# A change to a kernel

A Trainium2 kernel in raw Bass. Each change is traced through the code before it is run; then its result is given, and at the end why.

## The inputs

From the reference program:

~~~python
kernel_name = 'mk_adaln_attn_ffn_d4_seqx_r8_a2a9c1'
~~~

The reference program's inputs, by name, type and shape:

~~~text
x: float32 [4, 256, 256]
fside_BxSxS_0: float32 [4, 256, 256]
cond_512: float32 [4, 64]
L0_cond_w: float32 [256]
L0_cond_u: float32 [256]
L0_attn_w_qkv: float32 [256, 768]
L0_attn_b_qkv: float32 [768]
L0_attn_w_out: float32 [256, 256]
L0_attn_b_out: float32 [256]
L0_cond2_w: float32 [256]
L0_cond2_u: float32 [256]
L0_ffn_gate_w: float32 [16, 256]
L0_ffn_w13: float32 [16, 352, 256]
L0_ffn_w2: float32 [16, 256, 176]
L0_ffn_sw13: float32 [704, 256]
L0_ffn_sw2: float32 [256, 352]
L1_cond_w: float32 [256]
L1_cond_u: float32 [256]
L1_attn_key: float32 [2, 256, 256]
L1_attn_value: float32 [2, 256, 256]
L1_attn_Wqkv: float32 [768, 256]
L1_attn_Wproj: float32 [256, 256]
L1_attn_bproj: float32 [256]
L1_cond2_w: float32 [256]
L1_cond2_u: float32 [256]
L1_ffn_router_w: float32 [8, 256]
L1_ffn_gate_w: float32 [8, 176, 256]
L1_ffn_up_w: float32 [8, 176, 256]
L1_ffn_down_w: float32 [8, 256, 176]
L2_cond_w: float32 [256]
L2_cond_u: float32 [256]
L2_attn_A: float32 [256, 64]
L2_attn_B: float32 [256, 64]
L2_attn_C_w: float32 [256, 256]
L2_attn_C_b: float32 [256]
L2_attn_D_w: float32 [256, 256]
L2_attn_D_b: float32 [256]
L2_attn_log_delta: float32 [256]
L2_cond2_w: float32 [256]
L2_cond2_u: float32 [256]
L2_ffn_w_gate: float32 [1024, 256]
L2_ffn_w_up: float32 [1024, 256]
L2_ffn_w_down: float32 [256, 1024]
L2_ffn_ln_weight: float32 [1024]
L3_cond_w: float32 [256]
L3_cond_u: float32 [256]
L3_attn_Wq: float32 [256, 512]
L3_attn_Wk: float32 [256, 256]
L3_attn_Wv: float32 [256, 256]
L3_attn_Wo: float32 [512, 256]
L3_cond2_w: float32 [256]
L3_cond2_u: float32 [256]
L3_ffn_Wg: float32 [8, 256, 256]
L3_ffn_Wu: float32 [8, 256, 256]
L3_ffn_Wd: float32 [8, 256, 256]
L3_ffn_Ga: float32 [2, 256, 64]
L3_ffn_Gb: float32 [2, 64, 256]
L3_ffn_Ua: float32 [2, 256, 64]
L3_ffn_Ub: float32 [2, 64, 256]
L3_ffn_Da: float32 [2, 256, 64]
L3_ffn_Db: float32 [2, 64, 256]
L3_ffn_Wr: float32 [256, 8]
L3_ffn_temperature: float32 [1]
~~~

## The kernel

This version passes the check below. Parts that the changes do not touch are left out, as marked.

~~~python
from contextlib import ExitStack
import numpy as np
import concourse.bass as bass
from concourse import mybir
F32 = mybir.dt.float32
F32R = mybir.dt.float32r
BF16 = mybir.dt.bfloat16
ALU = mybir.AluOpType
ACT = mybir.ActivationFunctionType
AX = mybir.AxisListType
P = 128
B, T, C = 4, 256, 256
N = B * T
KC = C // P
HALF = N // 2
HEADS, SLOT = 16, 32
GROUPS = HEADS * SLOT // P
# ... lines 18 to 34 left out
def build(nc, io, out):
    ctx = ExitStack()
    with ctx:
# ... lines 38 to 41 left out
        banks = ctx.enter_context(nc.psum_tensor("bank", [P, 8, 512], F32))
        bank = [banks[:, i, :] for i in range(8)]
# ... lines 44 to 111 left out
        qk = c_rows[:, :, :].rearrange("p a (b t) -> p (a b) t", t=T)
# ... lines 113 to 158 left out
        def scan_dve(dve, back, ch, o):
# ... lines 160 to 167 left out
            if o:
                y = wkv_y[:, ch, :, :].rearrange("p a b -> p (a b)")
                src = y if back else keyed[:, ch, b, :, :].rearrange("p a b -> p (a b)")
# ... lines 171 to 195 left out
        def inv_act(act, o):
            den, n = wkv_y[:, :, 1, :], 2 * by_ln(o)
            act.wait_ge(wkv_den, o + 1)
            act.activation(den, den, ACT.Relu, bias=floor_c[:, 0:1]).then_inc(wkv_inv, 1)
            act.wait_ge(wkv_inv, inv_at(o) + 1)
            act.wait_ge(wkv_ev, o + 1)
            act.activation(wkv_e[:, :, :], den, ACT.Ln, bias=floor_c[:, 1:2]).then_inc(wkv_ln, 1)
            act.wait_ge(wkv_ln, n - 1)
            act.activation(wkv_e[:, :, :], wkv_e[:, :, :], ACT.Exp, scale=-1.0).then_inc(wkv_ln, 1)
# ... lines 205 to 227 left out
        def scale_act(act, ch, o):
            n, b = UNITS[o]
            act.wait_ge(wkv_fwd, 2 * o + ch + 1)
            y = wkv_y[:, ch, :, 0:T - 1]
            act.activation(y, y, ACT.Identity, scale=keep[:, ch, n * B + b:n * B + b + 1]).then_inc(wkv_scaled, 1)
# ... lines 233 to 240 left out
        def exp_act(act, o):
            n, b = UNITS[o]
            if by_ln(o):
                if o:
                    act.wait_ge(g_done, o)
            else:
                act.wait_ge(wkv_ev, o)
            if o:
                act.wait_ge(setup_a, (6, 7, 9, 10)[b])
                for ch in range(KC):
                    last = side_exp_act(act, wkv_e[:, ch, :], ch, n, b)
            else:
                for ch in range(KC):
                    last = act.activation(wkv_e[:, ch, :], side[:, ch, b * T:b * T + T], ACT.Exp, bias=wu[:, 1, ch, n:n + 1])
            last.then_inc(wkv_exp, 1)
        def sum_pool(pool, o):
            pool.wait_ge(wkv_ev, o + 1)
            pool.tensor_tensor(wkv_num[:, :, :], wkv_num[:, :, :], wkv_y[:, :, 0, :], ALU.add).then_inc(wkv_summed, 1)
# ... lines 259 to 310 left out
        def setup_pool(pool):
# ... lines 312 to 335 left out
            for g in range(GROUPS):
                pool.memset(sum_cols[:, g, g::GROUPS], 1.0).then_inc(const_p, 1)
                split = sum_rows[:, g, :].rearrange("p (j d) -> p j d", d=SLOT)
                pool.affine_select(out=split, in_=split, compare_op=ALU.not_equal, fill=1.0, base=-g,
                                   pattern=[[-SLOT, P // SLOT], [0, SLOT]], channel_multiplier=1).then_inc(const_p, 1)
                split = sum_pick[:, g, g::GROUPS].rearrange("p (j i) -> p j i", j=P // SLOT)
                pool.affine_select(out=split, in_=split, compare_op=ALU.not_equal, fill=1.0, base=-16,
                                   pattern=[[-SLOT, P // SLOT], [0, SLOT // GROUPS]], channel_multiplier=1).then_inc(const_p, 1)
# ... lines 344 to 413 left out
        def setup_dve(dve):
# ... lines 415 to 444 left out
            dve.memset(v_sb[:, :, 16::SLOT], 1.0).then_inc(slot_v, 1)
            dve.tensor_reduce(slot_one[:, :], ident[:, 16::SLOT], AX.X, ALU.add).then_inc(slot_v, 1)
# ... lines 447 to 488 left out
        n_copied = sem("n_copied")
# ... lines 490 to 492 left out
        n_v_ready = sem("n_v_ready")
        n_scores = sem("n_scores")
        n_maxed = sem("n_maxed")
        n_turned = sem("n_turned")
        n_added = sem("n_added")
        n_scores_t = sem("n_scores_t")
# ... lines 499 to 503 left out
        n_inv = sem("n_inv")
        n_spread = sem("n_spread")
        n_normed = sem("n_normed")
        n_out = sem("n_out")
# ... lines 508 to 514 stand in the diff
                self.x_ready, self.x_value = x_ready, x_value
                self.first, self.causal = first, causal
                self.W = 384 if causal else 512
                self.p_t = [prob_mem[:, 4 * self.W * i:4 * self.W * i + 4 * self.W].rearrange("p (j k) -> p j k", j=4) for i in range(2)]
                self.keys = ((0, 0, 0), (1, P if causal else 0, T))
                self.queries = ((0, 0, P if causal else T), (1, P if causal else T, T))
                self.maxes = act_s[:, 0, :].rearrange("p (i h c) -> p i h c", i=2, h=2)
                self.inv = act_s[:, 1, 0:T]
                self.tanh = work[:, 2:4, :] if causal else prob_mem[:, 0:2 * N].rearrange("p (k t) -> p k t", k=KC)
            def mixed(self, b):
                return attn_t if self.causal else work[:, b, :].rearrange("p (g t) -> p g t", t=T)
            def proj_pe(self, pe, b, n):
                f = self.first + b
                if n == 0:
# ... lines 529 to 548 stand in the diff
                                       w_attn[:, kc, 2 * GROUPS * P:ATTN_COLS], start=(kc == 0), stop=(kc == KC - 1))
# ... lines 550 to 598 stand in the diff
                if self.causal:
                    pe.wait_ge(n_masked, 4 * f + g + 1)
                else:
                    pe.wait_ge(n_exp, 4 * f + g + 1)
                if g == 0:
                    pe.wait_ge(n_v_ready, f + 1)
# ... lines 605 to 607 left out
                for k, q0, at in self.keys:
                    for j in range(4):
                        v0 = (4 * g + j) * SLOT
                        mm = pe.matmul(bank[6][SLOT * j:SLOT * j + SLOT, g % 2 * T + q0:g % 2 * T + T], v_sb[:, k, v0:v0 + SLOT],
                                       p[:, j, at:at + T - q0], start=(k == 0), stop=(k == 1), tile_position=(0, SLOT * j))
                mm.then_inc(n_mixed, 1)
# ... lines 614 to 620 stand in the diff
            def spread_bank(self, b, half):
                return bank[6] if half and b + 1 == B else bank[7]
            def spread_pe(self, pe, b, half):
                f = self.first + b
                pe.wait_ge(n_inv, f + 1)
                if half and b + 1 < B:
                    pe.wait_ge(n_added, 4 * f + 7)
# ... lines 628 to 632 left out
            def out_pe(self, pe, b):
                if b == 0:
                    pe.wait_ge(attn_w["L0_out"], 16)
                pe.wait_ge(n_normed, 2 * b + 2)
                for m in range(KC):
                    for ch in range(GROUPS):
                        mm = pe.matmul(self.out_at(b, m), w_out[:, ch, m * P:m * P + P], attn_t[:, ch, :],
                                       start=(ch == 0), stop=(ch == GROUPS - 1))
                mm.then_inc(n_out, 1)
            def tanh_act(self, act):
                if not self.causal:
                    for half in range(2):
                        act.wait_ge(self.x_ready, self.x_value + 2 * half)
                        tok = slice(half * HALF, half * HALF + HALF)
                        act.activation(self.tanh[:, :, tok], x[:, :, tok], ACT.Tanh, scale=0.5).then_inc(n_tanh, 1)
                    act.preload_act_table_set("natural_log_exp_and_others")
            def inputs(self, b):
                return hb if self.causal else G[:, G_SLOT[self.gate], :, b * T:b * T + T]
            def heads_act(self, act, b, n):
                if self.causal:
                    return
                f, pair = self.first + b, self.PAIRS[n]
                act.wait_ge(n_proj, 4 * f + n + 1)
                if n < 2 and b:
# ... lines 657 to 663 stand in the diff
                    a = act.activation(dst, src.rearrange("p (g t) -> p g t", g=2), ACT.Identity, bias=slot_one[:, 0:1])
                a.then_inc(n_copied, 1)
            def exp_act(self, act, b, g):
                i = 4 * (self.first + b) + g
                act.wait_ge(n_scores_t, i + 1)
                if i >= 2:
                    act.wait_ge(n_mixed, i - 1)
                act.activation(self.p_t[g % 2], banks[:, 2:6, 0:self.W], ACT.Exp).then_inc(n_exp, 1)
            def ctx_act(self, act, b, half):
                f = self.first + b
                act.wait_ge(n_mixed, 4 * f + 2 * half + 2)
                if half == 0 and b and self.causal:
                    act.wait_ge(n_out, f)
                act.activation(self.mixed(b)[:, 2 * half:2 * half + 2, :], bank[6].rearrange("p (g t) -> p g t", g=2), ACT.Copy)\
                   .then_inc(n_ctx, 1)
            def scale_act(self, act, b, i, ch):
                if i < len(self.units[b]):
                    scale_act(act, ch, self.units[b][i])
            def units_exp_act(self, act, b, i):
                if i < len(self.units[b]):
                    exp_act(act, self.units[b][i])
            def inv_act(self, act, b, i):
                if i < len(self.units[b]):
                    decay_act(act, self.units[b][i] + 1)
                    inv_act(act, self.units[b][i])
            def scan_dve(self, dve, b, i, back, ch):
                if i < len(self.units[b]):
                    scan_dve(dve, back, ch, self.units[b][i])
# ... lines 692 to 697 left out
            def gate_dve(self, dve, b):
                g = G[:, G_SLOT[self.gate], :, b * T:b * T + T]
                dve.wait_ge(n_tanh, self.first // 2 + b // 2 + 1)
                dve.wait_ge(g_done, UNITS.index((self.gate, b)) + 1)
                if self.causal and b:
                    dve.wait_ge(n_vproj, b)
                dve.scalar_tensor_tensor(out=hb[:, :, :] if self.causal else g, in0=self.tanh[:, :, b * T:b * T + T], scalar=1.0,
                                         in1=g, op0=ALU.add, op1=ALU.mult).then_inc(n_gated, 1)
            def values_dve(self, dve, b):
                f = self.first + b
                dve.wait_ge(n_vproj, f + 1)
                if f:
                    dve.wait_ge(n_mixed, 4 * f)
                dst = v_sb[:, :, :].rearrange("p t (h s) -> p t h s", s=SLOT)[:, :, :, 0:16]
                src = bank[7].rearrange("p (t h e) -> p t h e", t=2, e=16)
                if self.causal:
                    for tt in range(2):
                        v = dve.tensor_tensor(dst[:, tt], src[:, tt], bias_v[:, :].rearrange("p (h e) -> p h e", e=16), ALU.add)
                else:
                    for tt in range(2):
                        v = dve.tensor_copy(dst[:, tt], src[:, tt])
                v.then_inc(n_v_ready, 1)
            def rope_dve(self, dve, b, n):
                if not self.causal:
                    return
                pair = self.PAIRS[n]
# ... lines 724 to 730 stand in the diff
                                                 in1=turn_tab[:, pair // 2, :], op0=ALU.add, op1=ALU.mult)
                r.then_inc(n_copied, 1)
            def turn_weights_pool(self, pool):
                pool.wait_ge(attn_w["L0"], 16)
                w = [w_attn[:, kc, 0:2 * GROUPS * P].rearrange("p (h s) -> p h s", s=SLOT) for kc in range(KC)]
# ... lines 736 to 744 left out
            def tables_dve(self, dve):
# ... lines 746 to 750 left out
                rows = ([0] * 21 + [16] * 8 + [0] * 3, [0] * 17 + [21] * 4 + [0] * 4 + [21] * 4 + [0] * 3)
                sines = work[:, 1, 0:2 * T].rearrange("p (i t) -> p i t", i=2)
                dve.wait_ge(slot_v, 3)
                dve.stream_shuffle(turn_rows[:, 0:1], slot_one[:, :], rows[0]).then_inc(n_tab, 1)
                for i in range(2):
                    dve.stream_shuffle(turn_bias[:, i, :], bias_attn[:, i * GROUPS:i * GROUPS + GROUPS], bias[i]).then_inc(n_tab, 1)
# ... lines 757 to 759 left out
                dve.stream_shuffle(turn_rows[:, 1:2], turn_rows[:, 0:1], rows[1]).then_inc(n_tab, 1)
# ... lines 761 to 767 left out
            def max_dve(self, dve, b, p):
                f, g = self.first + b, p // 2
# ... lines 770 to 773 left out
                to = self.maxes[:, g % 2, :, SLOT * j + 16:SLOT * j + 64:SLOT]
                if self.causal:
                    for q, at, keys in self.queries:
                        r = dve.tensor_reduce(to[:, q, :], banks[:, 0:2, at:at + keys], AX.X, ALU.max, negate=True)
                else:
                    r = dve.tensor_reduce(to.rearrange("p h i -> p i h"), banks[:, 0:2, :].rearrange("p i (h k) -> p i h k", h=2),
                                          AX.X, ALU.max, negate=True)
                r.then_inc(n_maxed, 1)
            def add_dve(self, dve, b, g):
                dve.wait_ge(n_turned, 4 * (self.first + b) + g + 1)
                q = qk[:, g, :]
                dve.tensor_tensor(q, bank[7][:, 0:T], q, ALU.add).then_inc(n_added, 1)
            def inv_dve(self, dve, b):
                dve.wait_ge(n_sums, self.first + b + 1)
                dve.reciprocal(self.inv, bank[7][:, 0:T]).then_inc(n_inv, 1)
            def norm_dve(self, dve, b, half):
                dve.wait_ge(n_spread, 2 * (self.first + b) + half + 1)
                m = self.mixed(b)[:, 2 * half:2 * half + 2, :]
                dve.tensor_tensor(m, self.spread_bank(b, half).rearrange("p (g t) -> p g t", g=2), m, ALU.mult).then_inc(n_normed, 1)
            def tail_dve(self, dve, b):
                dve.wait_ge(n_out, self.first + b + 1)
# ... lines 795 to 799 left out
            def mask_pool(self, pool, b, g):
                if not self.causal:
                    return
                pool.wait_ge(n_exp, 4 * b + g + 1)
                for at in (0, 2 * P):
                    p = self.p_t[g % 2][:, :, at:at + P]
                    m = pool.affine_select(out=p, in_=p, compare_op=ALU.is_ge, fill=0.0, base=0,
                                           pattern=[[0, 4], [1, P]], channel_multiplier=-1)
                m.then_inc(n_masked, 1)
            def pool(self, pool):
                if not self.causal:
                    pool.wait_ge(self.x_ready, self.x_value)
# ... lines 812 to 828 stand in the diff
        class CausalAttention(SoftmaxAttention):
            def pe(self, pe):
                pe.wait_ge(attn_w[self.name], 16)
                pe.wait_ge(const_p, CONSTS)
                pe.wait_ge(w_turned, 12)
                pe.wait_ge(n_zeroed, 1)
# ... lines 835 to 876 stand in the diff
                self.sums_pe(pe, B - 1)
                F0.gate_pe(pe, 0, 0)
                self.spread_pe(pe, B - 1, 0)
                F0.up_pe(pe, 0, 0)
                self.spread_pe(pe, B - 1, 1)
                F0.logits_pe(pe, 0)
                self.out_pe(pe, B - 1)
            def act(self, act):
# ... lines 885 to 917 stand in the diff
            def dve(self, dve):
                dve.wait_ge(misc_in, 16 * 3)
                dve.wait_ge(n_zeroed, 1)
                self.gate_dve(dve, 0)
                keys_dve(dve)
                self.tables_dve(dve)
                dve.wait_ge(n_tab, 11)
                self.rope_dve(dve, 0, 0)
# ... lines 926 to 969 stand in the diff
                self.inv_dve(dve, B - 1)
                self.norm_dve(dve, B - 1, 0)
                self.norm_dve(dve, B - 1, 1)
                F0.mul_dve(dve, 0, 0)
                F0.lo_dve(dve, 0, 0)
                self.tail_dve(dve, B - 1)
        class OpenAttention(SoftmaxAttention):
            def pe(self, pe):
                pe.wait_ge(attn_w[self.name], 32)
                pe.wait_ge(n_zeroed, 2)
# ... lines 980 to 1019 stand in the diff
                self.mix_pe(pe, B - 1, 3)
                self.sums_pe(pe, B - 1)
                self.out_pe(pe, 1, range(B - 1))
# ... lines 1023 to 1030 left out
            def out_pe(self, pe, tb, sources):
                if sources[0] == 0 and tb == 0:
                    pe.wait_ge(n_maxed, 8 * (self.first + B))
                if sources[-1] == B - 1:
                    pe.wait_ge(n_normed, 2 * (self.first + B) - 1 + tb // 2)
                else:
                    pe.wait_ge(n_normed, 2 * (self.first + B) - 2)
# ... lines 1038 to 1042 left out
                    mm.then_inc(n_out, 1)
            def act(self, act):
                self.tanh_act(act)
                self.heads_act(act, 0, 0)
# ... lines 1047 to 1080 stand in the diff
                gate_exps_act(act, 6, range(B))
                F1.tanh_act(act, 0)
            def dve(self, dve):
                dve.wait_ge(n_zeroed, 2)
                for b in range(B):
                    self.max_dve(dve, b, 0)
                    self.scan_dve(dve, b, 0, False, 0)
                    if b == 0:
# ... lines 1089 to 1118 stand in the diff
                    self.scan_dve(dve, b, 1, True, 1)
                    self.den_dve(dve, b, 1)
                    self.made_dve(dve, b, 1)
                self.inv_dve(dve, B - 1)
                self.norm_dve(dve, B - 1, 0)
                self.norm_dve(dve, B - 1, 1)
# ... lines 1125 to 1149 left out
        class CappedAttention:
            PAIRS = (0, 2, 1, 3)
            WIDE = 384
            def __init__(self, gate, made, x_ready, x_value):
                self.gate, self.made = gate, made
                self.x_ready, self.x_value = x_ready, x_value
                self.qk = (qk, h.rearrange("p k (a t) -> p (k a) t", t=T))
# ... lines 1157 to 1160 left out
            def values_pe(self, pe, b):
# ... lines 1162 to 1166 left out
                for tt in range(2):
                    for kc in range(KC):
                        mm = pe.matmul(bank[4][:, tt * C:tt * C + C], hb[:, kc, tt * P:tt * P + P],
                                       w_attn[:, kc, 2 * GROUPS * P:ATTN_COLS], start=(kc == 0), stop=(kc == KC - 1))
                mm.then_inc(c_vproj, 1)
            def heads_pe(self, pe, b, n):
                to = bank[4] if n == 2 else bank[5]
# ... lines 1174 to 1183 left out
                for g in range(2):
                    for kc in range(KC):
                        mm = pe.matmul(to[:, g * T:g * T + T], w_attn[:, kc, (self.at(n).start + g) * P:(self.at(n).start + g + 1) * P],
# ... lines 1187 to 1190 left out
            def scores_pe(self, pe, b, g):
                if g in (0, 2):
                    pe.wait_ge(c_rope, 12 * b + (8 if g == 0 else 12))
                if 4 * b + g:
                    pe.wait_ge(c_cap, 4 * b + g)
                m = self.qk[b % 2]
                for k, q0, at in self.KEYS:
                    for j in range(4):
                        rows = slice(SLOT * j, SLOT * j + SLOT)
                        mm = pe.matmul(bank[j][:, at:at + T - q0], m[rows, GROUPS + g // 2, k * P:k * P + P], m[rows, g, q0:T],
                                       start=True, stop=True, tile_position=(SLOT * j, 0))
                mm.then_inc(c_scores, 1)
            def mix_pe(self, pe, b, g):
# ... lines 1204 to 1212 left out
                for k, q0, at in self.KEYS:
                    for j in range(4):
                        rows, v0 = slice(SLOT * j, SLOT * j + SLOT), b % 2 * C + (4 * (g // 2) + j) * SLOT
                        pe.matmul(bank[6][rows, q0:T], v_sb[:, k, v0:v0 + SLOT], p[:, j, at:at + T - q0],
                                  start=(k == 0), stop=(k == 1), tile_position=(0, SLOT * j))
                for k, q0, at in self.KEYS:
                    for j in range(4):
                        rows = slice(SLOT * j, SLOT * j + SLOT)
# ... lines 1221 to 1278 left out
            def heads_act(self, act, b, n):
                act.wait_ge(c_proj, 3 * b + n + 1)
                if n == 0 and b >= 2:
                    act.wait_ge(c_scores, 4 * (b - 1))
                src = bank[4] if n == 2 else bank[5]
                act.activation(self.qk[b % 2][:, self.at(n), :], src.rearrange("p (g t) -> p g t", g=2), ACT.Copy)\
                   .then_inc(c_copied, 1)
            def exp_act(self, act, b, g):
                i = 4 * b + g
                p = self.p_t[i % 2]
                act.wait_ge(c_scores, i + 1)
                if i >= 2:
                    act.wait_ge(c_mixed, i - 1)
                act.activation(p, banks[:, 0:4, 0:self.WIDE], ACT.Tanh, scale=1.0 / (16.0 * CAP)).then_inc(c_cap, 1)
                act.wait_ge(c_cap, i + 1)
                act.activation(p, p, ACT.Exp, scale=CAP).then_inc(c_exp, 1)
            def ctx_act(self, act, b, g):
                act.wait_ge(c_mixed, 4 * b + g + 1)
                if g == 0 and b >= 2:
                    act.wait_ge(c_out, b - 1)
                act.activation(self.mixed[b % 2][:, g, :], bank[6][:, 0:T], ACT.Copy).then_inc(c_ctx, 1)
# ... lines 1300 to 1338 left out
            def values_dve(self, dve, b):
                dve.wait_ge(c_vproj, b + 1)
                if b >= 2:
                    dve.wait_ge(c_mixed, 4 * (b - 1))
                dve.tensor_copy(v_sb[:, :, b % 2 * C:b % 2 * C + C], bank[4].rearrange("p (t c) -> p t c", t=2)).then_inc(c_v_ready, 1)
            def rope_dve(self, dve, b, n):
                at = 12 * b + 4 * n
                dst = self.qk[b % 2][:, self.at(n), :]
# ... lines 1347 to 1353 left out
                dve.tensor_tensor(rope_b[:, :, :], dst, cos, ALU.mult).then_inc(c_rope, 1)
                dve.stream_shuffle(rope_a[:, :, :], dst, ROPE32).then_inc(c_rope, 1)
# ... lines 1356 to 1358 left out
                dve.tensor_tensor(dst, rope_a[:, :, :], rope_b[:, :, :], ALU.add).then_inc(c_rope, 1)
            def norm_dve(self, dve, b):
                dve.wait_ge(c_mixed, 4 * b + 4)
                dve.reciprocal(self.SUM_INV, bank[7][:, 0:T]).then_inc(c_inv, 1)
                dve.wait_ge(c_ctx, 4 * b + 4)
                for half in range(2):
                    dve.wait_ge(c_spread, 2 * b + half + 1)
                    m = self.mixed[b % 2][:, 2 * half:2 * half + 2, :]
                    dve.tensor_tensor(m, bank[4 + half].rearrange("p (g t) -> p g t", g=2), m, ALU.mult).then_inc(c_normed, 1)
# ... lines 1368 to 1444 left out
        class Experts:
            PERIOD = 10
            def __init__(self, name, gate, order, plain, experts, rows, units, unit_from, x_ready, x_value, route_at, sources, before, k):
# ... lines 1448 to 1453 left out
                self.tanh, self.gated, self.hi, self.lo, self.logits, self.c_turned, self.c_copied, self.c_out, self.x_done = ffn_sems
# ... lines 1455 to 1464 left out
                first = c_rows[:, 0, :].rearrange("p (k t) -> p k t", k=KC) if name == "L3" else h[:, :, 0:HALF]
# ... lines 1466 to 1495 left out
            def sp(self, sp):
# ... lines 1497 to 1501 left out
                if self.name == "L0":
                    sp.wait_ge(n_copied, 4 * B)
# ... lines 1504 to 1575 left out
            def turn_pe(self, pe):
                L, E = self, self.E
                if L.plain:
                    pe.wait_ge(L.act_lo, L.count(1, 0))
                pe.wait_ge(L.r_step, L.route_steps)
                for half in range(2):
                    for tt in range(4):
                        mm = pe.transpose(bank[L.turn_banks[half]][0:E, tt * P:tt * P + P],
                                          route[:, 0, (half * 4 + tt) * E:(half * 4 + tt + 1) * E], ident[:, :])
                    mm.then_inc(L.c_turned, 1)
# ... lines 1586 to 1760 left out
            def sum_pool(self, pool, p, half):
                unit, i, _ = self.at(p, half)
                if unit is not None and i == 8:
                    sum_pool(pool, unit)
# ... lines 1765 to 1844 left out
            def dve(self, dve):
# ... lines 1846 to 1885 left out
                for half in range(2):
                    dve.wait_ge(L.down, L.count(L.chunks - 1, half))
                    for m in range(KC):
                        xs = x[:, m, half * HALF:half * HALF + HALF]
                        dve.tensor_tensor(xs, bank[4 + 2 * m + half][:, :], xs, ALU.add).then_inc(L.x_done, 1)
# ... lines 1891 to 1902 left out
            def largest_dve(self, dve, src):
                for t in range(TILES):
                    dve.max(self.top[:, t, :], src[:, t, :]).then_inc(self.r_step, 1)
# ... lines 1906 to 2036 left out
        def mixer_act(act):
            act.wait_ge(rest_in, 16 * 4)
            for half in range(2):
                tok = slice(half * HALF, half * HALF + HALF)
                act.wait_ge(F1.x_done, 6 + 2 * half)
# ... lines 2042 to 2120 left out
        def bit_pe(pe):
            def turn(pair):
                pe.wait_ge(bit_gated, pair // 2 + 1)
# ... lines 2124 to 2264 left out
        def bit_dve(dve):
            def scales(half):
                at, base = slice(4 * half, 4 * half + 4), BIT_STEPS[half]
                for pair in (2 * half, 2 * half + 1):
                    dve.wait_ge(bit_turned, pair + 1)
# ... lines 2270 to 2361 left out
        F0 = Experts("L0", 1, list(range(22, 25)) + list(range(22)), 3, 16, 176, list(range(8, 16)), 3, n_x_done, B, 0,
# ... lines 2363 to 2372 left out
        def _(sp):
# ... lines 2374 to 2397 left out
            for g in range(GROUPS):
                for j in range(4):
                    to, at = SLOT * j, SLOT * (2 * (j % 2) + g % 2)
# ... lines 2401 to 2405 left out
            sp.wait_ge(F3.x_done, 10)
            sp.dma_start(out[:, :, 0:HALF], x[:, :, 0:HALF]).then_inc(out_done, 16)
            for m in range(KC):
                sp.wait_ge(F3.x_done, 11 + m)
# ... lines 2410 to 2462 left out
def expert_chunks(gate, up, down):
    rows = gate.shape[0]
# ... lines 2465 to 2477 left out
    for first, dims in ((0, 4), (2, 32)):
# ... lines 2479 to 2547 left out
~~~

## The check

Each version is built for the chip and then run in the instruction-level simulator with its race detector on. The run must end, and the outputs must be finite and agree with the reference within bounds. A version can fail by a data race, a semaphore race, a deadlock, NaN or inf, wrong values, a read of memory that it has not written, or a refusal by the build. The simulator fills memory that was never written with NaN and refuses most reads of bytes that still belong to an earlier tile.

## Change 1, to the kernel above

~~~diff
--- before.py
+++ after.py
@@ -508,7 +508,7 @@
         n_x_done = sem("n_x_done")
         class SoftmaxAttention:
             PAIRS = (0, 2, 1, 3)
-            TURN = (2, 3, 0, 1)
+            PROJ = (0, 1, 7, 0)
             BIAS = {"L0": 2 * GROUPS, "L1": 2 * GROUPS + KC}
             def __init__(self, name, gate, units, x_ready, x_value, first, causal):
                 self.name, self.gate, self.units = name, gate, units
@@ -529,20 +529,18 @@
                     pe.wait_ge(n_gated, f + 1)
                     if b:
                         pe.wait_ge(n_maxed, 8 * f)
-                if n == 2 and b:
-                    pe.wait_ge(n_added, 4 * f)
-                if n == 2 and b == 0 and not self.causal:
-                    pe.wait_ge(F0.x_done, 4)
+                if n == 2:
+                    pe.wait_ge(n_added, 4 * f + 1)
                 if n == 3:
-                    pe.wait_ge(n_copied, 4 * f + 3)
-                pair, to = self.PAIRS[n], (bank[0], bank[1], bank[7], bank[7])[n]
+                    pe.wait_ge(n_maxed, 8 * f + 4)
+                pair, to = self.PAIRS[n], bank[self.PROJ[n]]
                 for g in range(2):
                     for kc in range(KC):
                         mm = pe.matmul(to[:, g * T:g * T + T], w_attn[:, kc, (pair * 2 + g) * P:(pair * 2 + g + 1) * P],
                                        self.inputs(b)[:, kc, :], start=(kc == 0), stop=(kc == KC - 1))
                 mm.then_inc(n_proj, 1)
             def values_pe(self, pe, b):
-                pe.wait_ge(n_added, 4 * (self.first + b) + 1)
+                pe.wait_ge(n_added, 4 * (self.first + b) + 2)
                 for tt in range(2):
                     for kc in range(KC):
                         mm = pe.matmul(bank[7][:, tt * C:tt * C + C], self.inputs(b)[:, kc, tt * P:tt * P + P],
@@ -550,49 +548,70 @@
                 mm.then_inc(n_vproj, 1)
             def heads(self, p):
                 return ((i, (2 * p + i) // 4, slice(SLOT * ((2 * p + i) % 4), SLOT * ((2 * p + i) % 4) + SLOT)) for i in range(2))
+            def behind(self, b, p):
+                return (b, p // 2 - 2) if p >= 4 else (b - 1, p // 2 + 2)
             def scores_pe(self, pe, b, p):
                 f = self.first + b
                 if p in (0, 4):
                     pe.wait_ge(n_copied, 4 * f + p // 2 + 2)
                 if p:
                     pe.wait_ge(n_maxed, 8 * f + p)
+                bt, g = self.behind(b, p)
+                if bt >= 0 and p % 2 == 0:
+                    self.scores_t_wait(pe, bt, g)
                 if self.causal:
                     for i in range(2):
                         pe.matmul(bank[i][:, 0:384], ident_bf[:, :], negmask[:, :], start=True, stop=False)
-                for q, at, keys in self.queries:
-                    for i, g, rows in self.heads(p):
-                        mm = pe.matmul(bank[i][:, at:at + keys], qk[rows, g, q * P:q * P + P], qk[rows, GROUPS + g, 0:keys],
+                for part in range(2):
+                    q, at, keys = self.queries[part]
+                    for i, gs, rows in self.heads(p):
+                        mm = pe.matmul(bank[i][:, at:at + keys], qk[rows, gs, q * P:q * P + P], qk[rows, GROUPS + gs, 0:keys],
                                        start=not self.causal, stop=q == 1 or not self.causal, tile_position=(rows.start, 0))
+                    if bt >= 0:
+                        mt = self.scores_t_part(pe, g, part, (0, 1) if p % 2 else (2, 3))
                 mm.then_inc(n_scores, 1)
+                if bt >= 0 and p % 2:
+                    mt.then_inc(n_scores_t, 1)
             def turn_pe(self, pe, b, g):
                 f = self.first + b
                 pe.wait_ge(n_maxed, 8 * f + 2 * g + 2)
-                if g == 0:
-                    pe.wait_ge(n_copied, 4 * f + 4)
+                if g == 0 and b:
+                    pe.wait_ge(n_added, 4 * f)
+                if g == 0 and b == 0 and not self.causal:
+                    pe.wait_ge(F0.x_done, 4)
                 if g == 1:
-                    pe.wait_ge(n_v_ready, f + 1)
-                if g == 2 and b:
-                    pe.wait_ge(n_normed, 2 * f - 1)
+                    pe.wait_ge(n_copied, 4 * f + 3)
+                if g == 2:
+                    if b:
+                        pe.wait_ge(n_normed, 2 * f - 1)
+                    else:
+                        pe.wait_ge(n_v_ready, f + 1)
                 if g == 3 and b:
                     if self.causal:
                         pe.wait_ge(n_x_done, f)
                     else:
                         pe.wait_ge(n_normed, 2 * f)
-                if g >= 2 and b == 0:
-                    pe.wait_ge(n_added, 4 * f + g)
+                if g == 3 and b == 0:
+                    pe.wait_ge(n_added, 4 * f + 3)
                 for q in range(2):
                     mm = pe.transpose(bank[7][:, q * P:q * P + P], self.maxes[:, g % 2, q, :], ident[:, :])
                 mm.then_inc(n_turned, 1)
-            def scores_t_pe(self, pe, b, g):
+            def scores_t_wait(self, pe, b, g):
                 i = 4 * (self.first + b) + g
                 pe.wait_ge(n_added, i + 1)
                 if i:
                     pe.wait_ge(n_exp, i)
-                for k, q0, at in self.keys:
-                    for j in range(4):
-                        rows = slice(SLOT * j, SLOT * j + SLOT)
-                        mm = pe.matmul(bank[2 + j][:, at:at + T - q0], qk[rows, GROUPS + g, k * P:k * P + P],
-                                       qk[rows, g, q0:T], start=True, stop=True, tile_position=(SLOT * j, 0))
+            def scores_t_part(self, pe, g, part, heads):
+                k, q0, at = self.keys[part]
+                for j in heads:
+                    rows = slice(SLOT * j, SLOT * j + SLOT)
+                    mm = pe.matmul(bank[2 + j][:, at:at + T - q0], qk[rows, GROUPS + g, k * P:k * P + P],
+                                   qk[rows, g, q0:T], start=True, stop=True, tile_position=(SLOT * j, 0))
+                return mm
+            def scores_t_pe(self, pe, b, g):
+                self.scores_t_wait(pe, b, g)
+                for part in range(2):
+                    mm = self.scores_t_part(pe, g, part, range(4))
                 mm.then_inc(n_scores_t, 1)
             def mix_pe(self, pe, b, g):
                 f = self.first + b
@@ -614,7 +633,10 @@
             def sums_pe(self, pe, b):
                 f = self.first + b
                 pe.wait_ge(n_ctx, 2 * f + 2)
-                pe.wait_ge(n_added, 4 * f + 6 if b + 1 < B else 4 * f + 4)
+                if b + 1 < B:
+                    pe.wait_ge(n_v_ready, f + 2)
+                else:
+                    pe.wait_ge(n_added, 4 * f + 4)
                 for g in range(GROUPS):
                     mm = pe.matmul(bank[7][:, 0:T], sum_pick[:, g, :], self.mixed(b)[:, g, :], start=(g == 0), stop=(g == GROUPS - 1))
                 mm.then_inc(n_sums, 1)
@@ -657,7 +679,7 @@
                     act.wait_ge(n_scores_t, 4 * f - 2)
                 if n >= 2 and b:
                     act.wait_ge(n_scores_t, 4 * f)
-                src, dst = (bank[0], bank[1], bank[7], bank[7])[n], qk[:, pair * 2:pair * 2 + 2, :]
+                src, dst = bank[self.PROJ[n]], qk[:, pair * 2:pair * 2 + 2, :]
                 if pair < 2:
                     a = act.activation(dst, src.rearrange("p (g t) -> p g t", g=2), ACT.Copy, scale=0.25)
                 else:
@@ -724,7 +746,7 @@
                 dve.wait_ge(n_proj, 4 * b + n + 1)
                 if b:
                     dve.wait_ge(n_scores_t, 4 * b - 2 if n < 2 else 4 * b)
-                src = (bank[0], bank[1], bank[7], bank[7])[n]
+                src = bank[self.PROJ[n]]
                 for g in range(2):
                     r = dve.scalar_tensor_tensor(out=qk[:, 2 * pair + g, :], in0=src[:, g * T:g * T + T],
                                                  scalar=turn_bias[:, pair // 2, 2 * pair % 4 + g:2 * pair % 4 + g + 1],
@@ -812,17 +834,18 @@
                     pool.memset(act_s[:, 0, :], 0.0).then_inc(n_zeroed, 1)
                 for b in range(B):
                     if b:
+                        self.mask_pool(pool, b - 1, 1)
+                        self.mask_pool(pool, b - 1, 2)
                         self.mask_pool(pool, b - 1, 3)
+                    self.sum_pool(pool, b, 0)
                     self.mask_pool(pool, b, 0)
-                    self.sum_pool(pool, b, 0)
-                    self.mask_pool(pool, b, 1)
-                    self.mask_pool(pool, b, 2)
                     self.sum_pool(pool, b, 1)
                     if not self.causal and b == B - 2:
                         for p in (0, 1):
                             F1.gu_pool(pool, p)
                             F1.d_pool(pool, p)
-                self.mask_pool(pool, B - 1, 3)
+                for g in range(1, 4):
+                    self.mask_pool(pool, B - 1, g)
             def sum_pool(self, pool, b, i):
                 if i < len(self.units[b]):
                     sum_pool(pool, self.units[b][i])
@@ -835,42 +858,42 @@
                 self.proj_pe(pe, 0, 0)
                 self.proj_pe(pe, 0, 1)
                 for b in range(B):
-                    if b:
-                        self.scores_t_pe(pe, b - 1, 3)
+                    self.scores_pe(pe, b, 0)
+                    if b:
+                        self.mix_pe(pe, b - 1, 1)
+                    self.scores_pe(pe, b, 1)
+                    self.turn_pe(pe, b, 0)
+                    self.scores_pe(pe, b, 2)
+                    if b:
                         self.mix_pe(pe, b - 1, 2)
-                    self.scores_pe(pe, b, 0)
                     self.proj_pe(pe, b, 2)
-                    self.scores_pe(pe, b, 1)
+                    self.scores_pe(pe, b, 3)
                     self.proj_pe(pe, b, 3)
-                    self.scores_pe(pe, b, 2)
                     if b:
                         self.mix_pe(pe, b - 1, 3)
-                    self.turn_pe(pe, b, 0)
-                    self.scores_pe(pe, b, 3)
+                    self.turn_pe(pe, b, 1)
+                    self.scores_pe(pe, b, 4)
                     self.values_pe(pe, b)
-                    self.scores_pe(pe, b, 4)
-                    self.turn_pe(pe, b, 1)
-                    self.scores_t_pe(pe, b, 0)
+                    self.scores_pe(pe, b, 5)
                     if b:
                         self.sums_pe(pe, b - 1)
-                    self.scores_pe(pe, b, 5)
+                    self.scores_pe(pe, b, 6)
                     if b:
                         self.spread_pe(pe, b - 1, 0)
-                    self.scores_pe(pe, b, 6)
-                    self.scores_t_pe(pe, b, 1)
+                    self.mix_pe(pe, b, 0)
                     self.turn_pe(pe, b, 2)
-                    self.mix_pe(pe, b, 0)
+                    self.scores_pe(pe, b, 7)
                     if b:
                         self.spread_pe(pe, b - 1, 1)
-                    self.scores_pe(pe, b, 7)
-                    self.scores_t_pe(pe, b, 2)
                     if b:
                         self.out_pe(pe, b - 1)
-                    self.mix_pe(pe, b, 1)
                     self.turn_pe(pe, b, 3)
                     if b + 1 < B:
                         self.proj_pe(pe, b + 1, 0)
+                    if b + 1 < B:
                         self.proj_pe(pe, b + 1, 1)
+                self.scores_t_pe(pe, B - 1, 2)
+                self.mix_pe(pe, B - 1, 1)
                 self.scores_t_pe(pe, B - 1, 3)
                 self.mix_pe(pe, B - 1, 2)
                 self.mix_pe(pe, B - 1, 3)
@@ -885,33 +908,39 @@
                 act.wait_ge(misc_in, 16 * 3)
                 self.tanh_act(act)
                 for b in range(B):
+                    if b:
+                        self.exp_act(act, b - 1, 1)
                     self.units_exp_act(act, b, 0)
-                    if b:
-                        self.exp_act(act, b - 1, 3)
-                    self.scale_act(act, b, 0, 0)
-                    self.scale_act(act, b, 0, 1)
-                    if b:
-                        self.ctx_act(act, b - 1, 1)
-                    self.exp_act(act, b, 0)
+                    self.scale_act(act, b, 0,0)
+                    self.scale_act(act, b, 0,1)
+                    if b:
+                        self.ctx_act(act, b - 1, 0)
+                    if b:
+                        self.exp_act(act, b - 1, 2)
                     if b == B - 1:
                         gate_exps_act(act, 2, (0, 1))
+                    self.inv_act(act, b, 0)
+                    if b:
+                        self.exp_act(act, b - 1, 3)
                     if b == 0:
                         act.wait_ge(n_gated, self.first + 1)
-                    self.inv_act(act, b, 0)
-                    self.exp_act(act, b, 1)
+                    if b:
+                        self.ctx_act(act, b - 1, 1)
                     if b == B - 1:
                         gate_exps_act(act, 2, (2, 3))
-                    self.exp_act(act, b, 2)
+                    self.exp_act(act, b, 0)
+                    self.scale_act(act, b, 1,0)
                     if b == B - 1:
                         act.wait_ge(n_gated, B)
                         gate_exps_act(act, 3, (0, 1))
-                    self.scale_act(act, b, 1, 0)
-                    self.scale_act(act, b, 1, 1)
-                    self.ctx_act(act, b, 0)
+                    self.scale_act(act, b, 1,1)
+                    self.units_exp_act(act, b, 1)
                     if b == B - 1:
                         gate_exps_act(act, 3, (2, 3))
-                    self.units_exp_act(act, b, 1)
                     self.inv_act(act, b, 1)
+                self.exp_act(act, B - 1, 1)
+                self.exp_act(act, B - 1, 2)
+                self.ctx_act(act, B - 1, 0)
                 self.exp_act(act, B - 1, 3)
                 F0.tanh_act(act, 0)
                 self.ctx_act(act, B - 1, 1)
@@ -926,44 +955,45 @@
                 self.rope_dve(dve, 0, 1)
                 for b in range(B):
                     self.max_dve(dve, b, 0)
-                    self.rope_dve(dve, b, 2)
                     self.scan_dve(dve, b, 0, False, 0)
                     self.max_dve(dve, b, 1)
                     self.scan_dve(dve, b, 0, False, 1)
-                    self.rope_dve(dve, b, 3)
+                    self.add_dve(dve, b, 0)
                     self.max_dve(dve, b, 2)
-                    self.add_dve(dve, b, 0)
                     self.scan_dve(dve, b, 0, True, 0)
                     self.max_dve(dve, b, 3)
+                    self.rope_dve(dve, b, 2)
+                    self.rope_dve(dve, b, 3)
+                    self.add_dve(dve, b, 1)
                     self.scan_dve(dve, b, 0, True, 1)
+                    self.max_dve(dve, b, 4)
                     self.values_dve(dve, b)
-                    self.max_dve(dve, b, 4)
-                    self.add_dve(dve, b, 1)
                     self.den_dve(dve, b, 0)
+                    self.max_dve(dve, b, 5)
                     if b:
                         self.inv_dve(dve, b - 1)
-                    self.max_dve(dve, b, 5)
-                    if b:
-                        self.norm_dve(dve, b - 1, 0)
                     self.made_dve(dve, b, 0)
                     self.max_dve(dve, b, 6)
+                    if b:
+                        self.norm_dve(dve, b - 1, 0)
+                    self.scan_dve(dve, b, 1, False, 0)
                     self.add_dve(dve, b, 2)
-                    self.scan_dve(dve, b, 1, False, 0)
+                    self.max_dve(dve, b, 7)
                     if b:
                         self.norm_dve(dve, b - 1, 1)
                     self.scan_dve(dve, b, 1, False, 1)
-                    self.max_dve(dve, b, 7)
                     if b + 1 < B:
                         self.gate_dve(dve, b + 1)
                     if b:
                         self.tail_dve(dve, b - 1)
+                    self.add_dve(dve, b, 3)
+                    if b + 1 < B:
+                        self.rope_dve(dve, b + 1, 0)
+                    if b + 1 < B:
+                        self.rope_dve(dve, b + 1, 1)
                     self.scan_dve(dve, b, 1, True, 0)
-                    self.add_dve(dve, b, 3)
                     self.scan_dve(dve, b, 1, True, 1)
                     self.den_dve(dve, b, 1)
-                    if b + 1 < B:
-                        self.rope_dve(dve, b + 1, 0)
-                        self.rope_dve(dve, b + 1, 1)
                     self.made_dve(dve, b, 1)
                 F0.gate_h_dve(dve, 0)
                 F0.low_h_dve(dve, 0)
@@ -980,40 +1010,40 @@
                 self.proj_pe(pe, 0, 0)
                 self.proj_pe(pe, 0, 1)
                 for b in range(B):
-                    if b:
-                        self.scores_t_pe(pe, b - 1, 3)
+                    self.scores_pe(pe, b, 0)
+                    if b:
+                        self.mix_pe(pe, b - 1, 1)
+                    self.scores_pe(pe, b, 1)
+                    self.turn_pe(pe, b, 0)
+                    self.scores_pe(pe, b, 2)
+                    if b:
                         self.mix_pe(pe, b - 1, 2)
                     self.proj_pe(pe, b, 2)
-                    self.scores_pe(pe, b, 0)
+                    self.scores_pe(pe, b, 3)
                     self.proj_pe(pe, b, 3)
-                    self.scores_pe(pe, b, 1)
-                    self.scores_pe(pe, b, 2)
                     if b:
                         self.mix_pe(pe, b - 1, 3)
-                    self.turn_pe(pe, b, 0)
-                    self.scores_pe(pe, b, 3)
+                    self.turn_pe(pe, b, 1)
+                    self.scores_pe(pe, b, 4)
                     self.values_pe(pe, b)
-                    self.scores_pe(pe, b, 4)
-                    self.turn_pe(pe, b, 1)
-                    self.scores_t_pe(pe, b, 0)
+                    self.scores_pe(pe, b, 5)
                     if b:
                         self.sums_pe(pe, b - 1)
-                    self.scores_pe(pe, b, 5)
-                    self.scores_t_pe(pe, b, 1)
                     self.scores_pe(pe, b, 6)
                     if b:
                         self.spread_pe(pe, b - 1, 0)
                     self.mix_pe(pe, b, 0)
                     self.turn_pe(pe, b, 2)
+                    self.scores_pe(pe, b, 7)
                     if b:
                         self.spread_pe(pe, b - 1, 1)
-                    self.scores_pe(pe, b, 7)
-                    self.scores_t_pe(pe, b, 2)
                     self.turn_pe(pe, b, 3)
-                    self.mix_pe(pe, b, 1)
                     if b + 1 < B:
                         self.proj_pe(pe, b + 1, 0)
+                    if b + 1 < B:
                         self.proj_pe(pe, b + 1, 1)
+                self.scores_t_pe(pe, B - 1, 2)
+                self.mix_pe(pe, B - 1, 1)
                 self.scores_t_pe(pe, B - 1, 3)
                 self.out_pe(pe, 0, range(B - 1))
                 self.mix_pe(pe, B - 1, 2)
@@ -1047,34 +1077,40 @@
                 self.heads_act(act, 0, 1)
                 for b in range(B):
                     if b:
+                        self.exp_act(act, b - 1, 1)
+                    self.scale_act(act, b, 0,0)
+                    self.scale_act(act, b, 0,1)
+                    if b:
+                        self.ctx_act(act, b - 1, 0)
+                    if b:
+                        self.exp_act(act, b - 1, 2)
+                    self.units_exp_act(act, b, 0)
+                    self.heads_act(act, b, 2)
+                    self.heads_act(act, b, 3)
+                    if b:
                         self.exp_act(act, b - 1, 3)
-                    self.heads_act(act, b, 2)
-                    self.scale_act(act, b, 0, 0)
-                    self.heads_act(act, b, 3)
-                    self.scale_act(act, b, 0, 1)
-                    self.units_exp_act(act, b, 0)
-                    if b:
-                        self.ctx_act(act, b - 1, 1)
                     if b == 0:
                         act.wait_ge(n_gated, self.first + B)
+                    if b:
+                        self.ctx_act(act, b - 1, 1)
+                    self.inv_act(act, b, 0)
                     self.exp_act(act, b, 0)
-                    self.inv_act(act, b, 0)
-                    self.exp_act(act, b, 1)
-                    self.exp_act(act, b, 2)
-                    self.scale_act(act, b, 1, 0)
-                    self.ctx_act(act, b, 0)
-                    self.scale_act(act, b, 1, 1)
+                    self.scale_act(act, b, 1,0)
+                    self.scale_act(act, b, 1,1)
                     self.units_exp_act(act, b, 1)
                     if b + 1 < B:
                         self.heads_act(act, b + 1, 0)
+                    if b + 1 < B:
                         self.heads_act(act, b + 1, 1)
-                    if b + 1 == B:
-                        self.exp_act(act, b, 3)
                     self.inv_act(act, b, 1)
                     if b == B - 2:
                         for p in (0, 1):
                             F1.split_gu_act(act, p)
                             F1.split_d_act(act, p)
+                self.exp_act(act, B - 1, 1)
+                self.exp_act(act, B - 1, 2)
+                self.ctx_act(act, B - 1, 0)
+                self.exp_act(act, B - 1, 3)
                 self.ctx_act(act, B - 1, 1)
                 act.wait_ge(n_proj, 4 * (self.first + B))
                 act.wait_ge(n_vproj, self.first + B)
@@ -1089,30 +1125,30 @@
                         self.gate_dve(dve, 1)
                     self.max_dve(dve, b, 1)
                     self.scan_dve(dve, b, 0, False, 1)
+                    self.add_dve(dve, b, 0)
                     self.max_dve(dve, b, 2)
                     self.scan_dve(dve, b, 0, True, 0)
-                    self.add_dve(dve, b, 0)
                     self.max_dve(dve, b, 3)
                     self.scan_dve(dve, b, 0, True, 1)
                     if b == 0:
                         self.gate_dve(dve, 2)
                         self.gate_dve(dve, 3)
-                    self.values_dve(dve, b)
                     self.add_dve(dve, b, 1)
                     self.max_dve(dve, b, 4)
+                    self.values_dve(dve, b)
                     self.den_dve(dve, b, 0)
+                    self.max_dve(dve, b, 5)
                     if b:
                         self.inv_dve(dve, b - 1)
-                    self.max_dve(dve, b, 5)
                     self.made_dve(dve, b, 0)
+                    self.max_dve(dve, b, 6)
                     if b:
                         self.norm_dve(dve, b - 1, 0)
-                    self.max_dve(dve, b, 6)
+                    self.scan_dve(dve, b, 1, False, 0)
                     self.add_dve(dve, b, 2)
-                    self.scan_dve(dve, b, 1, False, 0)
+                    self.max_dve(dve, b, 7)
                     if b:
                         self.norm_dve(dve, b - 1, 1)
-                    self.max_dve(dve, b, 7)
                     self.scan_dve(dve, b, 1, False, 1)
                     self.add_dve(dve, b, 3)
                     self.scan_dve(dve, b, 1, True, 0)
~~~

### Trace

**Step 1. Inventory, in the diff's order.**
- `PROJ = (0, 1, 7, 0)` replaces `TURN`: the fourth projection goes to bank 0.
- `proj_pe`: n=2 waits `n_added`, n=3 waits `n_maxed`; `values_pe` waits one more `n_added`.
- `scores_pe` carries parts of an earlier group's transposed scores (banks 2 to 5, `n_scores_t`), chosen by `behind`.
- `turn_pe`: new bank 7 guards. `scores_t_*` is split. `sums_pe` waits `n_v_ready`.
- `heads_act` and `rope_dve` read `bank[self.PROJ[n]]`.
- `pool`: masks 1 to 3 of b-1 move to the next trip.
- The causal `pe`, `act` and `dve` orders, and the open ones, are rewritten.

**Step 2. Bank 0 and the fourth projection.** Does proj n=3 overwrite live scores? It waits `n_maxed, 8 * f + 4`, so maxima 0 to 3 are taken. The next writer, scores p=4, waits `n_copied, 4 * f + p // 2 + 2` = 4f+4, so the copy out of bank 0 is finished. Closed by those two waits.

**Step 3. Bank 7 sequence.** For b=1, causal, f=1, the users in PE order are, with `out_pe` of b=0 (behind `n_normed` 2) between spread half 1 and turn 3:
- turn 0, behind `n_added` 4;
- proj 2, behind `n_added` 5;
- turn 1, behind `n_copied` 7;
- values, behind `n_added` 6;
- sums of b=0, behind `n_v_ready` 0+2 = 2;
- spread half 0, behind `n_inv` 1;
- turn 2, behind `n_normed` 2·1-1 = 1;
- spread half 1, behind `n_added` 7;
- turn 3, behind `n_x_done` 1.

Each wait names the reader of the preceding contents. For b=0 turn 2 waits `n_v_ready` and turn 3 waits `n_added, 4 * f + 3`. In the open pass turn 0 takes the `F0.x_done` wait, and the first scores_t (p=4) follows it on PE. No overwrite is found.

**Step 4. Interleaved matmuls.** `behind(b, p)` gives p=4,5 → (b,0); 6,7 → (b,1); 0,1 → (b-1,2); 2,3 → (b-1,3). Even p fills heads 2,3 (banks 4,5), odd p heads 0,1 (banks 2,3). Scores at even p use row strips 0 and 32, at odd p 64 and 96, into banks 0 and 1. Could two row tiles meet in one bank? The bank sets are disjoint, each scores_t head j keeps bank 2+j and strip 32j, and in banks 0 and 1 the scores of one p wait `n_maxed, 8 * f + p` before they follow those of the p before. `mt.then_inc(n_scores_t, 1)` sits on the last matmul of odd p. The Trainium skill's TensorE page states that matmuls complete in program order, so the increment covers the even-p part too. The `n_exp, i` wait at even p protects all four banks from the previous exponent's read. Sound.

**Step 5. Reuse of qk.** `rope_dve(b+1, 0)` waits `n_scores_t` 4(b+1)-2 = 4b+2, which S7 of trip b supplies. `rope_dve(b+1, 2)` waits 4(b+1), which S3 of trip b+1 supplies, and DVE reaches it after max 3, which itself needs S3. Data is safe.

**Step 6. Causal trip b=0: does it finish?** ACT runs units_exp, the scales, `inv_act(0,0)`, then `exp_act(0,0)`. PE reaches S4 (needs `n_added` 1, `n_exp` 0), values and S5; the mix of b-1 is skipped. DVE goes through add 1, scan back, max 4, values and den, freeing inv and then exp(0,0). S6 needs `n_exp` 1, now available. Later `mix_pe(0,0)` needs mask 0, which Pool issues after sum(0,0). Trip 0 proceeds.

**Step 7. Causal trip b=1, first half.** ACT: `exp_act(0,1)` needs `n_scores_t` 2 (S7 of trip 0). PE: S0 needs `n_added` 3 and `n_exp` 2, then mix(0,1) needs `n_masked` 2, then S1, turn 0. DVE: max 0, scan, max 1, scan, add 0. ACT scales, then ctx(0,0), then exp(0,2) after S1 gives `n_scores_t` 3. S2 needs `n_exp` 3: supplied. mix(0,2), proj 2, S3 and proj 3 follow, with max 3 feeding `n_maxed` 12. DVE then does rope 2 and rope 3.

**Step 8. Trip b=1, where each engine stands next.** Is the circle open?
- PE: after `self.proj_pe(pe, b, 3)` comes `self.mix_pe(pe, b - 1, 3)`, with `pe.wait_ge(n_masked, 4 * f + g + 1)` = 4. Behind it in the same stream is `self.turn_pe(pe, b, 1)`.
- Pool: `mask_pool(pool, 0, 3)` waits `n_exp, 4`.
- ACT: `n_exp` 4 comes from `exp_act(act, 0, 3)`, which the new order puts after `self.inv_act(act, b, 0)`. That calls module-level `inv_act`, which begins with `act.wait_ge(wkv_den, o + 1)`.
- DVE: the new order is rope 2, rope 3, `self.add_dve(dve, b, 1)`, `self.scan_dve(dve, b, 0, True, 1)`, max 4, values, `self.den_dve(dve, b, 0)`. `add_dve` waits `n_turned, 4 * (self.first + b) + g + 1` = 6, which is turn(1,1) on PE.

So PE waits for Pool, Pool for ACT, ACT for DVE, DVE for PE's next instruction.

**Step 9. Can the ACT link be broken by an unseen line?** The lines that increment `wkv_den` are left out. The Relu it guards works in place on `wkv_y[:, :, 1, :]` over all channels, and the backward scan reads `y` from `wkv_y` for ch. The backward scan of ch 1 stands after add 1, as does `den_dve`. Whichever of these raises the count, it lies beyond the blocked add. `units` is also unprinted; an empty `units[1]` would skip inv, but `units[b][0]` and `units[b][1]` scans are woven through each trip and `F0`'s own units start at 8, which fits two per batch here. In the removed order `exp_act(act, b - 1, 3)` preceded `inv_act(act, b, 0)`, so this link did not exist.

**Step 10. Open pass, briefly.** There ACT issues `exp_act(act, b - 1, 3)` before ctx and `inv_act(act, b, 0)`. Its preceding `heads_act` 2 and 3 need proj 2 and 3, both ahead of mix(b-1,3) on PE. `units_exp_act` asks only for earlier unit state and `setup_a` as far as printed. The same circle does not form.

**Step 11. Forecast.** No race or wrong value was found in the bank and qk moves. The four-engine circle in the causal trip b=1 does not depend on timing: PE stops at mix(0,3), Pool at mask(0,3), ACT at the `wkv_den` wait, DVE at add(1,1). The run is expected to stop there; the only doubt lies in the unprinted increment of `wkv_den` and the unprinted unit lists.

Verdict before the run: it deadlocks (chance of passing: 5 in 100).

### Result

The version deadlocked.

~~~text
DeadlockException: Deadlock detected!
simulate(): machine quiescent with 53 timeline(s) still parked — deadlock:
  core 0 I-2423: parked on SemWait { wait: SyncWait { sync_type: semaphore, id: 148, ant_name: Some("n_turned"), wait_mode: sem_ge_imm, wait_value: Some(6), wait_reg: None }, receive_overhead_ns: 7 }
  core 0 I-506: parked on SemWait { wait: SyncWait { sync_type: semaphore, id: 107, ant_name: Some("wkv_bwd"), wait_mode: sem_ge_imm, wait_value: Some(8), wait_reg: None }, receive_overhead_ns: 8 }
  core 0 I-5078: parked on SemWait { wait: SyncWait { sync_type: semaphore, id: 152, ant_name: Some("n_masked"), wait_mode: sem_ge_imm, wait_value: Some(4), wait_reg: None }, receive_overhead_ns: 29 }
[cut]
~~~

## Trying a fix

Step 8 found this circle. `n_masked` 4 is PE's wait in `mix_pe` for group 3 of batch 0; `n_turned` 6 is DVE's in `add_dve(1, 1)`. The owner of `wkv_bwd` 8 is not printed. ACT must issue `exp_act(act, b - 1, 3)` before `inv_act(act, b, 0)`.

~~~diff
--- before.py
+++ after.py
@@ -918,9 +918,9 @@
                     if b:
                         self.exp_act(act, b - 1, 2)
+                    if b:
+                        self.exp_act(act, b - 1, 3)
                     if b == B - 1:
                         gate_exps_act(act, 2, (0, 1))
                     self.inv_act(act, b, 0)
-                    if b:
-                        self.exp_act(act, b - 1, 3)
                     if b == 0:
                         act.wait_ge(n_gated, self.first + 1)
~~~

`exp_act(0, 3)` needs `n_scores_t` 4 from scores p=3 and `n_mixed` 2, both ahead of PE's stop. Pool then masks, PE reaches turn 1, and DVE goes on to `den_dve`, which likely frees ACT's `inv_act`. The wait values and the order of exponents stay the same. The remaining risk is a second circle or a race in left-out waits, or in the open pass. Chance of passing: 77 in 100.

The patched version passed the check.

The pass confirms that the exponent's place before `inv_act` opens the circle, and that no second one forms in either pass; the patched version was not run on a chip. The patch cures the fault. ACT gives up starting `inv_act` ahead of that exponent. In the last trip the exponent also precedes `gate_exps_act(act, 2, (0, 1))`, a move not tested alone. The forecast's link from `den_dve` to `inv_act` is a guess at left-out lines.

## Why change 1 failed

The deciding rule comes from the code: an engine's stream stops at an unmet wait, so a wait must not precede the work that its own signal depends on. Before the change, ACT issued the exponent of group 3 ahead of `self.inv_act(act, b, 0)`, which protected these lines.

A chip would hang too: the Trainium skill's hang page lists unsatisfiable semaphore waits as a cause. Not run there.

The trace in hindsight. Steps 8 and 9 decided it. Step 8 is incomplete in one link: "That calls module-level `inv_act`, which begins with `act.wait_ge(wkv_den, o + 1)`" leaves out `decay_act(act, self.units[b][i] + 1)`, which the method calls first. The message does not name the engine parked on `wkv_bwd`, and the body of `decay_act` is left out. If that park is ACT's, inside `decay_act`, step 11's "ACT at the `wkv_den` wait" is false; the printed lines do not settle it. Either way ACT stops inside the method `inv_act`, before the exponent: in trip 1 the patch moves the exponent ahead of that call alone, and the deadlock ends.

Step 1 is false on one mask: the mask of group 3 of b-1 already stood in the next trip, and only masks 1 and 2 moved there.

Step 9 rested on the unprinted unit lists and the unprinted `wkv_den` increment. The deadlock, and its end once the exponent went first, indicate that trip 1 has real unit work. The patched version supports step 10's finding that the open pass does not form the circle.

To carry over. When a change reorders several in-order engine queues at once, follow each wait to its producer, through helper calls as well, and check that no queue must pass its own blocked instruction to release it.
